# A change to a kernel

A Trainium2 kernel in raw Bass. Each change is traced through the code before it is run; then its result is given, and at the end why.

## The inputs

From the reference program:

~~~python
kernel_name = 'mk_vit_tower_d4_tok_img1024_r4_b042b9'
~~~

The reference program's inputs, by name, type and shape:

~~~text
x: float32 [16, 3, 112, 112]
L0_tok_W1: float32 [768, 256]
L0_tok_b1: float32 [256]
L0_tok_W2: float32 [256, 256]
L0_tok_b2: float32 [256]
L0_attn_Wq: float32 [512, 256]
L0_attn_Wkv_down: float32 [64, 256]
L0_attn_Wk_up: float32 [512, 64]
L0_attn_Wv_up: float32 [512, 64]
L0_attn_Wo: float32 [256, 512]
L0_ffn_Wg: float32 [256, 8]
L0_ffn_Ws1: float32 [256, 512]
L0_ffn_Ws3: float32 [256, 512]
L0_ffn_Ws2: float32 [512, 256]
L0_ffn_We1: float32 [8, 256, 512]
L0_ffn_We3: float32 [8, 256, 512]
L0_ffn_We2: float32 [8, 512, 256]
L1_attn_W1_q: float32 [64, 256]
L1_attn_W2_q: float32 [64, 256]
L1_attn_W1_k: float32 [64, 256]
L1_attn_W2_k: float32 [64, 256]
L1_attn_W_v: float32 [256, 256]
L1_attn_b_v: float32 [256]
L1_attn_W_out: float32 [256, 256]
L1_attn_b_out: float32 [256]
L1_ffn_w1: float32 [1024, 256]
L1_ffn_b1: float32 [1024]
L1_ffn_w2: float32 [256, 1024]
L1_ffn_b2: float32 [256]
L2_attn_Wq: float32 [256, 256]
L2_attn_bq: float32 [256]
L2_attn_Wk: float32 [256, 256]
L2_attn_bk: float32 [256]
L2_attn_Wv: float32 [256, 256]
L2_attn_bv: float32 [256]
L2_attn_Wo: float32 [256, 256]
L2_attn_bo: float32 [256]
L2_attn_conv_w: float32 [16, 16, 3]
L2_attn_conv_b: float32 [16]
L2_ffn_q_proj_w: float32 [128, 256]
L2_ffn_router_w: float32 [48, 128]
L2_ffn_aux_keys: float32 [1024, 128]
L2_ffn_aux_values: float32 [1024, 256]
L2_ffn_reliability_mask: float32 [1024]
L2_ffn_unc_w1: float32 [64, 256]
L2_ffn_unc_b1: float32 [64]
L2_ffn_unc_w2: float32 [1, 64]
L2_ffn_unc_b2: float32 [1]
L2_ffn_gate_w1: float32 []
L2_ffn_gate_bias: float32 []
L3_attn_Wq: float32 [256, 256]
L3_attn_Wk: float32 [256, 256]
L3_attn_Wv: float32 [256, 256]
L3_attn_Wo: float32 [256, 256]
L3_ffn_W_r: float32 [256, 256]
L3_ffn_W_k: float32 [256, 256]
L3_ffn_W_v: float32 [256, 256]
L3_ffn_mu_r: float32 [256]
L3_ffn_mu_k: float32 [256]
~~~

## The kernel

This version passes the check below. Parts that the changes do not touch are left out, as marked.

~~~python
from contextlib import ExitStack
from itertools import zip_longest
import numpy as np
import concourse.bass as bass
from concourse import mybir
ALU = mybir.AluOpType
ACT = mybir.ActivationFunctionType
AX = mybir.AxisListType
F32 = mybir.dt.float32
F16 = mybir.dt.float16
F8 = mybir.dt.float8e4
BF = mybir.dt.bfloat16
U32 = mybir.dt.uint32
P = 128
IMAGES = 16
TOK = 49
SLOT = 64
PAIR = 2
TILES = IMAGES // PAIR
LANES = 2
STEPS = TILES // LANES
VALID = PAIR * TOK
D = 256
DC = D // P
# ... lines 25 to 27 left out
HD = D // HEADS
# ... lines 29 to 33 left out
BIG_D = BIG_HEADS * BIG_HD
BIG_C = BIG_D // P
BIG_PAIRS = BIG_HEADS // 2
RANK = 64
# ... lines 38 to 41 left out
HALF = IMAGES * TOK // 2
# ... lines 43 to 53 left out
QFF = 1024
QC = QFF // P
# ... lines 56 to 58 left out
KPAD = KOUT * BLOCKS + 2
BLOCKS_A = 5
BOT = 128
RD = 48
RDP = 64
SLOTS = 1024
SC = SLOTS // P
UNC = 64
MASKED = -1e30
# ... lines 68 to 73 stand in the diff
    out = ap.unsqueeze(axis)
# ... lines 75 to 82 left out
    def done(self, i, lane):
        return i * LANES + (self.base + lane + 1)
class Own:
    def __init__(self, sem):
        self.sem, self.n = sem, 0
class Chain:
    def __init__(self, eng, own):
        self.eng, self.own = eng, own
    def add(self, ins):
        self.own.n += 1
        ins.then_inc(self.own.sem, 1)
        return self.own.n
    def wait(self, n):
        self.eng.wait_ge(self.own.sem, n)
    def link(self, ins):
        self.wait(self.add(ins))
def lanes(i):
    return range(LANES) if i is not None else ()
# ... lines 101 to 108 left out
def build(nc, a, out):
    with ExitStack() as ctx:
        def sb(name, shape, dt=F32):
            return ctx.enter_context(nc.sbuf_tensor(name, shape, dt))
        def sem(name):
            return ctx.enter_context(nc.semaphore(name))
        ps = ctx.enter_context(nc.psum_tensor("ps", [P, 8, 512], F32))
        def bank(lane, k):
            return ps[:, 4 * lane + k, :]
# ... lines 118 to 122 left out
            def take(self, shape, dt=F32):
                n = int(np.prod(shape[1:]))
                words = n * mybir.dt.size(dt) // 4
                assert self.at + words <= self.size, (self.at, words, self.size)
                v = self.base[0:shape[0], self.at:self.at + words]
                self.at += words
                if dt != self.dt:
                    v = v.bitcast(dt)
                if len(shape) > 2:
                    names = [f"d{k}" for k in range(len(shape) - 1)]
                    v = v.rearrange(f"p ({' '.join(names)}) -> p {' '.join(names)}",
                                    **{k: s for k, s in zip(names, shape[1:])})
                return v
# ... lines 136 to 161 left out
        wd0 = load("big", "big_down", chunked("big_down"))
# ... lines 163 to 180 left out
        qw1 = load("quant", "q_w1", chunked("q_w1"))
        qb1 = load("quant", "q_b1")
# ... lines 183 to 185 left out
        cbq = load("conv", "conv_bq")
        cwk = load("conv", "conv_wk", chunked("conv_wk"))
        cbk = load("conv", "conv_bk")
# ... lines 189 to 198 left out
        mqp = load("memory", "mem_q", chunked("mem_q"))
        mrw = load("memory", "mem_r")
# ... lines 201 to 204 left out
        uw1 = load("memory", "unc_w1", chunked("unc_w1"))
        ub1 = load("memory", "unc_b1", rows("unc_b1"))
# ... lines 207 to 215 left out
        mwk = load("mix", "mix_k", chunked("mix_k"))
        mwv = load("mix", "mix_v", chunked("mix_v"))
        mmu = load("mix", "mix_mu")
        loaded = {g: sem("loaded_" + g) for g in loads}
        def need(eng, group):
            eng.wait_ge(loaded[group], 16 * len(loads[group]))
# ... lines 222 to 225 left out
        half_power = sb("half_power", [P, 1])
# ... lines 227 to 230 left out
        spare_late = sb("spare_late", [P, LANES])
        spare_act = sb("spare_act", [P, LANES])
        xn = sb("xn", [P, LANES, D])
        xT = sb("xT", [P, LANES, DC, P])
# ... lines 235 to 244 left out
        x_slots = nc.dram_tensor("x_slots", [SPILL + 2 * TILES * (P - VALID), D], F32)
        y_slots = nc.dram_tensor("y_slots", [SPILL, D], F32)
        cut = Carver(padded, padded_words)
# ... lines 248 to 256 stand in the diff
        ones_set = sem("ones_set")
        stored = sem("stored")
        def images(ap):
            r = len(ap.shape)
# ... lines 261 to 266 stand in the diff
            return ap.rearrange(f"{names} (b s) -> {names} b s", b=PAIR)
        norm_sems = {k: sem("norm_" + k) for k in ("stats", "veps", "rstd", "xn", "xT_psum", "xT")}
        NORMS = ("big", "experts", "lines", "quant", "conv", "memory", "rope", "mix")
        attention_sems = {k: sem("small_" + k) for k in (
# ... lines 271 to 273 left out
        room_sems = {"room": sem("room")}
        ROOMS = ("big", "lines", "quant", "conv", "memory", "rope", "mix")
        early, late_part = Own(sem("dve_early")), Own(sem("dve_late"))
        own_pool = Own(sem("pool_own"))
        def all_read(dve, room, steps=STEPS):
# ... lines 279 to 298 left out
        def norm_start(dve, s, chain, nxt, into=None):
# ... lines 300 to 305 left out
        def norm_finish(dve, s, nxt, into=None):
# ... lines 307 to 403 left out
            nc.vector.tensor_tensor(h[:, n], h[:, n], src, ALU.add).then_inc(room["room"], 1)
# ... lines 405 to 414 left out
        def tokens_stage():
# ... lines 416 to 459 left out
            def scalar(act, before):
                need(act, "tokens")
                act.wait_ge(zeroed, 5)
                with act.Fori(0, STEPS) as i:
                    for l in range(LANES):
                        act.wait_ge(u_psum, done(i, l))
                        for m in range(DC):
                            last = nc.scalar.activation(images(hid[:, l, m]),
                                                        compact(bank(l, 0)[:, m * VALID:(m + 1) * VALID]),
                                                        ACT.Silu, bias=b1t[:, m:m + 1])
                        last.then_inc(hid_ready, 1)
            def vector(dve, before):
                need(dve, "tokens_out")
                with dve.Fori(0, STEPS) as i:
                    for l in range(LANES):
                        dve.wait_ge(y_psum, done(i, l))
# ... lines 476 to 480 left out
                nc.gpsimd.memset(credit[:], 0.0).then_inc(room_sems["room"], LANES)
            return dict(sync=sync, tensor=tensor, scalar=scalar, vector=vector, gpsimd=gpsimd)
        def big_stage():
            cut = Carver(arena, arena_words)
            cut.take([P, TILES, PC, P])
            q_fold = cut.take([P, DC, BIG_C, 2, RANK])
            o_fold = cut.take([P, BIG_C, D])
            latT = cut.take([P, LANES, P])
# ... lines 489 to 493 left out
            e = {k: sem("big_" + k) for k in (
                "fold_q_psum", "fold_q", "fold_o_psum", "fold_o", "q_psum", "q", "lat_psum", "lat", "latV", "scores",
                "shifted", "probs", "pT_psum", "pT", "o_psum", "on", "oT_psum", "oT", "y_psum")}
            def half(g):
                return slice(SLOT * g, SLOT * (g + 1))
            def tensor(pe, before):
# ... lines 500 to 508 left out
                for m in range(BIG_C):
                    if m == 2:
                        pe.wait_ge(e["fold_q"], 2)
                    for g in range(2):
                        mm = pe.matmul(bank(1 - m // 2, 2 + g)[half(g), (m % 2) * D:(m % 2 + 1) * D],
                                       wv0[half(g), m], wo0[half(g), m], start=True, stop=True)
# ... lines 515 to 523 stand in the diff
                            for g in range(2):
# ... lines 525 to 531 stand in the diff
                    yield
                    for l in lanes(nxt):
                        norm_turn(pe, s, nxt, l)
                    yield
# ... lines 536 to 556 stand in the diff
                    for l in lanes(cur):
                        pe.wait_ge(e["probs"], done(cur, l))
                        flat = probs[:, l].rearrange("p h k -> p (h k)")
                        for m in range(BIG_C):
# ... lines 561 to 583 left out
                    for l in lanes(cur):
# ... lines 585 to 588 left out
                        mm.then_inc(e["y_psum"], 1)
                return rounds(pe, steps, before)
            def scalar(act, before):
# ... lines 592 to 597 left out
                def steps(nxt, cur):
# ... lines 599 to 611 left out
                                             scale=float(BIG_HD) ** -0.5).then_inc(e["probs"], 1)
# ... lines 613 to 620 stand in the diff
                        act.wait_ge(e["pT_psum"], done(cur, l))
                        nc.scalar.copy(pT[:, l], bank(l, 2).rearrange("p (q t) -> p q t", q=BIG_C)
# ... lines 623 to 630 left out
            def vector(dve, before):
# ... lines 632 to 638 left out
                first, second = Chain(dve, early), Chain(dve, late_part)
                def steps(nxt, cur):
# ... lines 641 to 644 left out
                    for l in lanes(cur):
                        dve.wait_ge(e["scores"], done(cur, l))
                        sc = banks(l, 2, 2)[:, :, 0:BIG_C * TOK].rearrange("p g (m k) -> p g m k", m=BIG_C)
                        mx = smax[:, l, 0:BIG_HEADS].rearrange("p (g m) -> p g m", g=2)
                        second.link(nc.vector.tensor_reduce(mx, sc, AX.X, ALU.max))
# ... lines 650 to 658 stand in the diff
                        dve.wait_ge(e["o_psum"], done(cur, l))
                        w = RANK + 1
                        o = banks(l, 2, 2)[:, :, 0:4 * w].rearrange("p g (m d) -> p g m d", m=4)
                        rd = rden[:, l, 0:BIG_HEADS].rearrange("p (g m) -> p g m", g=2)
                        second.link(nc.vector.reciprocal(rd, o[:, :, :, RANK]))
                        nc.vector.tensor_tensor(on[:, l].rearrange("p (m g d) -> p g m d", g=2, m=4),
                                                o[:, :, :, 0:RANK], spread(rd, 3, RANK), ALU.mult
                                                ).then_inc(e["on"], 1)
                    for l in lanes(nxt):
# ... lines 668 to 674 stand in the diff
                        dve.wait_ge(e["y_psum"], done(cur, l))
                        nc.vector.tensor_tensor(h[:, tile_of(cur, l)], h[:, tile_of(cur, l)],
                                                bank(l, 3)[:, 0:D], ALU.add).then_inc(room["room"], 1)
                    if nxt is None:
# ... lines 679 to 684 left out
        def experts_stage():
# ... lines 686 to 724 left out
            e = {k: sem("moe_" + k) for k in (
# ... lines 726 to 739 left out
                sp.wait_ge(room_sems["room"], TILES + LANES)
# ... lines 741 to 922 left out
                nc.vector.tensor_tensor(both[:, 0:TILES], chosen[:, 0], chosen[:, 1], ALU.add).then_inc(e["both"], 1)
# ... lines 924 to 1019 left out
        def lines_stage():
# ... lines 1021 to 1163 left out
            def gpsimd(pool):
                need(pool, "lines")
                chain = Chain(pool, own_pool)
                for i in range(STEPS):
                    norm_powers(pool, s, i)
                    for l in range(LANES):
                        pool.wait_ge(e["qk"], done(i, l))
# ... lines 1171 to 1185 left out
        def quant_stage():
            cut = late
            w8 = cut.take([P, QC, D], F8)
            b16 = cut.take([P, D], F16)
# ... lines 1190 to 1220 stand in the diff
                        mm.then_inc(e["y_psum"], 1)
                return rounds(pe, steps, before)
# ... lines 1223 to 1235 stand in the diff
                        norm_keep(act, s, nxt, l)
                return rounds(act, steps, before)
            def vector(dve, before):
                need(dve, "quant")
                first, second = Chain(dve, early), Chain(dve, late_part)
                def steps(nxt, cur):
                    if nxt is None:
                        all_read(dve, room, steps=STEPS - 1)
                    if nxt == 0:
# ... lines 1245 to 1256 stand in the diff
                        yield
                        yield
                    if nxt == 0:
# ... lines 1260 to 1271 stand in the diff
                    if cur is None:
                        nc.vector.tensor_copy(w8, qw2[:], saturate=False).then_inc(e["w8"], 1)
                        nc.vector.tensor_copy(b16, qb2[:]).then_inc(e["w8"], 1)
                    yield
                    norm_finish(dve, s, nxt)
                    for l in lanes(cur):
                        dve.wait_ge(e["w8"], 2)
                        dve.wait_ge(e["y_psum"], done(cur, l))
# ... lines 1280 to 1289 left out
        def conv_stage():
            v, cut = small_buffers()
            scores, probs, pT = v["scores"], v["probs"], v["pT"]
            kpad = cut.take([P, LANES, DC, PAIR, KPAD])
# ... lines 1294 to 1298 left out
            e = {k: sem("conv_" + k) for k in ("clear", "band", "qk_psum", "qT", "kpad", "kbd_lo", "kbd_hi",
# ... lines 1300 to 1303 left out
            def tensor(pe, before):
                need(pe, "conv")
                def steps(nxt, cur):
# ... lines 1307 to 1319 left out
                    for l in lanes(nxt):
# ... lines 1321 to 1335 stand in the diff
                    for l in lanes(cur):
# ... lines 1337 to 1345 left out
                    yield
# ... lines 1347 to 1353 stand in the diff
                                for c in range(DC):
                                    lhs = kbd(l, c)[:, b, j * KOUT:j * KOUT + KWIN].rearrange("p k h -> p (k h)")
                                    mm = pe.matmul(bank(l, b)[c * SLOT:(c + 1) * SLOT, j * TOK:(j + 1) * TOK],
                                                   lhs, v["qT"][:, l, c, SLOT * b:SLOT * b + TOK],
# ... lines 1358 to 1363 left out
            def scalar(act, before):
                need(act, "conv")
                def steps(nxt, cur):
# ... lines 1367 to 1380 left out
                    for l in lanes(nxt):
                        act.wait_ge(e["clear"], 2)
                        act.wait_ge(e["raw_psum"], done(nxt, l))
                        for b in range(PAIR):
                            last = nc.scalar.copy(raw[:, l, b, :, 0:TOK],
                                                  bank(l, b)[:, 0:BLOCKS * TOK].rearrange("p (j q) -> p j q", j=BLOCKS))
# ... lines 1387 to 1393 stand in the diff
            def vector(dve, before):
# ... lines 1395 to 1403 left out
                first, second = Chain(dve, early), Chain(dve, late_part)
                def steps(nxt, cur):
# ... lines 1406 to 1409 left out
                    for l in lanes(cur):
# ... lines 1411 to 1416 left out
                                spread(spread(cbias[:], 2, KOUT), 1, nb), ALU.add))
# ... lines 1418 to 1433 stand in the diff
                        block_keys(dve, nxt, l, 0, "kbd_lo")
# ... lines 1435 to 1445 left out
            def gpsimd(pool):
                need(pool, "conv")
                pool.wait_ge(norm_sems["stats"], NORMS.index("conv") * TILES)
                nc.gpsimd.memset(kpad, 0.0).then_inc(e["clear"], 1)
# ... lines 1450 to 1455 left out
        def memory_stage():
# ... lines 1457 to 1467 left out
            doubt = cut.take([P, TILES, UNC])
            qT = cut.take([BOT, LANES, VALID])
# ... lines 1470 to 1475 left out
            e = {k: sem("mem_" + k) for k in (
# ... lines 1477 to 1481 left out
            def tensor(pe, before):
                need(pe, "memory")
# ... lines 1484 to 1490 stand in the diff
                                           start=True, stop=True)
                        mm.then_inc(e["scores"], 1)
                    yield
                    if cur is None:
# ... lines 1495 to 1503 left out
                    yield
# ... lines 1505 to 1513 stand in the diff
                    for l in lanes(cur):
                        pe.wait_ge(e["w"], done(cur, l))
                        for c in range(SC):
                            mm = pe.transpose(bank(l, 2 + c // 4)[:, (c % 4) * P:(c % 4 + 1) * P],
# ... lines 1518 to 1527 stand in the diff
                        pe.wait_ge(e["wT_hi"], done(cur, l))
# ... lines 1529 to 1536 left out
            def scalar(act, before):
                need(act, "memory")
                def steps(nxt, cur):
# ... lines 1540 to 1543 left out
                    for l in lanes(cur):
                        act.wait_ge(e["rest"], done(cur, l))
                        nc.scalar.activation(scores[:, l].rearrange("p (g n) -> p g n", g=2), banks(l, 2, 2), ACT.Exp,
                                             bias=lowest[:, l:l + 1])
# ... lines 1548 to 1559 left out
                nc.scalar.activation(flat(logvar), flat(logvar), ACT.Ln, bias=one[:, 0:1]).then_inc(e["logvar"], 1)
                nc.scalar.activation(doubt, doubt, ACT.Gelu).then_inc(e["doubt"], 1)
                act.wait_ge(e["learned"], 1)
                nc.scalar.activation(learned, learned, ACT.Sigmoid, bias=scalars[:, 0:1]).then_inc(e["trust"], 1)
# ... lines 1564 to 1566 left out
            def vector(dve, before):
                need(dve, "memory")
                first, second = Chain(dve, early), Chain(dve, late_part)
                def steps(nxt, cur):
# ... lines 1571 to 1586 left out
                    if nxt == 0:
                        for l in lanes(nxt):
                            norm_apply(dve, s, nxt, l)
                        norm_stats(dve, s, first, nxt + 1)
                    yield
                    for l in lanes(cur):
                        dve.wait_ge(e["exps"], done(cur, l))
                        nc.vector.scalar_tensor_tensor(out=scores[:, l], in0=rest[:, l], scalar=0.5 * MASKED,
# ... lines 1595 to 1613 stand in the diff
                    if nxt is not None:
                        first.wait(n)
                        first.add(nc.vector.memset(spare[:], 0.0))
                    for l in lanes(nxt):
                        n = first.add(nc.vector.bn_aggr(spread_mv[:, l], stat[:, l]))
                    if nxt is not None:
                        first.wait(n)
# ... lines 1621 to 1637 left out
                dve.wait_ge(e["doubt"], 1)
                chain.link(nc.vector.tensor_tensor(doubt, doubt, spread(uw2[:], 1, TILES), ALU.mult))
                nc.vector.tensor_reduce(learned, doubt, AX.X, ALU.add).then_inc(e["learned"], 1)
# ... lines 1641 to 1663 left out
        def rope_stage():
# ... lines 1665 to 1750 left out
            def vector(dve, before):
                need(dve, "rope")
                clear_probs(dve, probs)
                first, second = Chain(dve, early), Chain(dve, late_part)
                def steps(nxt, cur):
# ... lines 1756 to 1768 left out
                    for l in lanes(nxt):
                        dve.wait_ge(e["qk_psum"], done(nxt, l))
                        qk = bank(l, 1).rearrange("p (h d) -> p h d", d=HD)
# ... lines 1772 to 1799 left out
        def mix_stage():
# ... lines 1801 to 1804 left out
            cut.at = second_words
# ... lines 1806 to 1812 stand in the diff
            e = {k: sem("mix_" + k) for k in ("shifted", "r", "k", "r_psum", "k_psum", "opened", "kact",
                                              "v_psum", "positive", "h")}
            def mu(ap, side):
                return spread(spread(ap[:, side * DC:(side + 1) * DC], 2, PAIR), 3, TOK)
            def blocks(ap):
                return ap.rearrange("p (c b) k -> p c b k", b=PAIR)
            def sync(sp):
                with sp.Fori(0, STEPS) as i:
                    for l in range(LANES):
                        for b in range(PAIR):
                            sp.wait_ge(e["h"], done(i, l))
                            sp.dma_start(out[i * (LANES * PAIR) + (PAIR * l + b)],
                                         h[SLOT * b:SLOT * b + TOK, tile_of(i, l)]).then_inc(stored, 16)
                sp.wait_ge(stored, 16 * IMAGES)
# ... lines 1827 to 1840 stand in the diff
                            mm = pe.matmul(bank(l, 2)[:, 0:D], mixed[:, l, 0, c], mwr[:, c],
# ... lines 1842 to 1844 left out
# ... lines 1845 to 1854 stand in the diff
            def scalar(act, before):
                def steps(nxt, cur):
                    for l in lanes(nxt):
                        act.wait_ge(s["xT_psum"], s.done(nxt, l))
# ... lines 1859 to 1871 stand in the diff
            def vector(dve, before):
# ... lines 1873 to 1876 left out
                first = Chain(dve, early)
                def steps(nxt, cur):
# ... lines 1879 to 1881 left out
                    for l in lanes(nxt):
                        dve.wait_ge(e["shifted"], done(nxt, l))
                        for side, name in ((1, "k"), (0, "r")):
# ... lines 1885 to 1888 left out
                            nc.vector.tensor_tensor(images(mixed[:, l, side]), blocks(now[:, l, side]),
                                                    blocks(earlier[:, l, side]), ALU.add).then_inc(e[name], 1)
# ... lines 1891 to 1956 left out
    up = np.stack([np.concatenate([t["L0_ffn_We1"], t["L0_ffn_Ws1"][None]]),
                   np.concatenate([t["L0_ffn_We3"], t["L0_ffn_Ws3"][None]])], 1)
# ... lines 1959 to 2036 left out
~~~

## The check

Each version is built for the chip and then run in the instruction-level simulator with its race detector on. The run must end, and the outputs must be finite and agree with the reference within bounds. A version can fail by a data race, a semaphore race, a deadlock, NaN or inf, wrong values, a read of memory that it has not written, or a refusal by the build. The simulator fills memory that was never written with NaN and refuses most reads of bytes that still belong to an earlier tile.

## Change 1, to the kernel above

~~~diff
--- before.py
+++ after.py
@@ -68,6 +68,8 @@
 EPS = 1e-5
 def done(i, lane):
     return i * LANES + (lane + 1)
+def after(i):
+    return i + 1
 def tile_of(i, lane):
     return i * LANES + lane
 def spread(ap, axis, n):
@@ -248,9 +250,10 @@
         rqT = cut.take([P, LANES, P])
         hq = cut.take([P, LANES, QC, P], F8)
         mixed = cut.take([P, LANES, 2, DC, P])
-        q0T = mixed.rearrange("p l j c t -> p l (j c) t")
+        q0T = mixed.rearrange("p l j c t -> p (l j c t)").rearrange("p (m l t) -> p m l t", m=BIG_C, l=LANES)
         kact = cut.take([P, LANES, DC, P])
         hid = kact
+        kact2 = kact.rearrange("p l c t -> p (l c) t").rearrange("p (c l) t -> p c l t", l=LANES)
         shifted = cut.take([P, LANES, DC * PAIR, SLOT + 1])
         zeros = cut.take([P, HALF])
         zeroed = sem("zeroed")
@@ -261,6 +264,10 @@
             names = " ".join(f"x{k}" for k in range(r - 1))
             v = ap.rearrange(f"{names} (b s) -> {names} b s", b=PAIR)
             return v[(slice(None),) * r + (slice(0, TOK),)]
+        def both_lanes(ap):
+            return ap.rearrange("p l (b s) -> p l b s", b=PAIR)[:, :, :, 0:TOK]
+        def all_images(ap):
+            return ap.rearrange("p (l b s) -> p l b s", l=LANES, b=PAIR)
         def compact(ap):
             r = len(ap.shape)
             names = " ".join(f"x{k}" for k in range(r - 1))
@@ -515,9 +522,10 @@
                     if m % 2 == 1:
                         mm.then_inc(e["fold_o_psum"], 1)
                 def steps(nxt, cur):
-                    for l in lanes(cur):
-                        pe.wait_ge(e["q"], done(cur, l))
-                        pe.wait_ge(e["lat"], done(cur, l))
+                    if cur is not None:
+                        pe.wait_ge(e["q"], done(cur, LANES - 1))
+                        pe.wait_ge(e["lat"], after(cur))
+                    for l in lanes(cur):
                         pe.wait_ge(e["latV"], done(cur, l))
                         pe.wait_ge(room["room"], room.done(cur, l))
                         for m in range(BIG_C):
@@ -525,7 +533,7 @@
                                 for b in range(PAIR):
                                     mm = pe.matmul(
                                         bank(l, 2 + g)[half(b), m * TOK:(m + 1) * TOK],
-                                        q0T[half(g), l, m, half(b)],
+                                        q0T[half(g), m, l, half(b)],
                                         latT[half(g), l, SLOT * b:SLOT * b + TOK],
                                         start=True, stop=True)
                         mm.then_inc(e["scores"], 1)
@@ -536,21 +544,25 @@
                     yield
                     if cur is None:
                         pe.wait_ge(e["fold_q"], 2)
-                    for l in lanes(nxt):
-                        pe.wait_ge(s["xT"], s.done(nxt, l))
+                    if nxt is not None:
+                        pe.wait_ge(s["xT"], s.done(nxt, LANES - 1))
                         for c in range(DC):
-                            pe.matmul(compact(bank(l, 1)[:, 0:VALID]), wd0[:, c], images(xT[:, l, c]),
+                            pe.matmul(all_images(bank(0, 1)[:, 0:LANES * VALID]), wd0[:, c], both_lanes(xT[:, :, c]),
                                       start=(c == 0), stop=(c == DC - 1))
+                    for l in lanes(nxt):
                         for c in range(DC):
-                            mm = pe.matmul(bank(l, 1)[:, P:P + RANK], xT[:, l, c], wd0[:, c, 0:RANK],
+                            mm = pe.matmul(bank(l, 1)[:, 256:256 + RANK], xT[:, l, c], wd0[:, c, 0:RANK],
                                            start=(c == 0), stop=(c == DC - 1))
                         mm.then_inc(e["lat_psum"], 1)
+                    if nxt is not None:
+                        n = LANES * VALID
                         for m in range(BIG_C):
                             for c in range(DC):
-                                mm = pe.matmul(compact(bank(l, 0)[:, m * VALID:(m + 1) * VALID]),
-                                               q_fold[:, c, m].rearrange("p g r -> p (g r)"), images(xT[:, l, c]),
+                                mm = pe.matmul(all_images(bank(m // 2, 0)[:, m % 2 * n:(m % 2 + 1) * n]),
+                                               q_fold[:, c, m].rearrange("p g r -> p (g r)"), both_lanes(xT[:, :, c]),
                                                start=(c == 0), stop=(c == DC - 1))
-                        mm.then_inc(e["q_psum"], 1)
+                            if m % 2 == 1:
+                                mm.then_inc(e["q_psum"], 1)
                     if cur is None:
                         pe.wait_ge(e["fold_o"], 4)
                     yield
@@ -613,8 +625,8 @@
                     yield
                     for l in lanes(nxt):
                         act.wait_ge(e["q_psum"], done(nxt, l))
-                        nc.scalar.copy(images(q0T[:, l]),
-                                       compact(bank(l, 0)[:, 0:BIG_C * VALID].rearrange("p (m t) -> p m t", m=BIG_C))
+                        nc.scalar.copy(q0T[:, 2 * l:2 * l + 2].rearrange("p m l (b s) -> p m (l b) s", b=PAIR)[:, :, :, 0:TOK],
+                                       bank(l, 0)[:, 0:2 * LANES * VALID].rearrange("p (m q s) -> p m q s", m=2, s=TOK)
                                        ).then_inc(e["q"], 1)
                     yield
                     for l in lanes(cur):
@@ -650,9 +662,9 @@
                         nc.vector.tensor_tensor(probs[:, l, :, 0:TOK].rearrange("p (m g) k -> p g m k", g=2), sc,
                                                 spread(mx, 3, TOK), ALU.subtract).then_inc(e["shifted"], 1)
                     yield
-                    for l in lanes(nxt):
-                        dve.wait_ge(e["lat_psum"], done(nxt, l))
-                        nc.vector.tensor_copy(images(latT[:, l]), compact(bank(l, 1)[:, 0:VALID])
+                    if nxt is not None:
+                        dve.wait_ge(e["lat_psum"], done(nxt, LANES - 1))
+                        nc.vector.tensor_copy(both_lanes(latT), all_images(bank(0, 1)[:, 0:LANES * VALID])
                                               ).then_inc(e["lat"], 1)
                     yield
                     for l in lanes(cur):
@@ -668,7 +680,7 @@
                         for b in range(PAIR):
                             for g in range(2):
                                 last = nc.vector.tensor_copy(latV[SLOT * g:SLOT * g + TOK, l, b, 0:RANK],
-                                                             bank(l, 1)[SLOT * b:SLOT * b + TOK, P:P + RANK])
+                                                             bank(l, 1)[SLOT * b:SLOT * b + TOK, 256:256 + RANK])
                         last.then_inc(e["latV"], 1)
                     norm_finish(dve, s, nxt)
                     for l in lanes(cur):
@@ -1190,31 +1202,35 @@
             y16 = cut.take([P, LANES, D], F16)
             s = Shared(norm_sems, NORMS.index("quant"))
             room = Shared(room_sems, ROOMS.index("quant"))
-            e = {k: sem("quant_" + k) for k in ("up_lo", "up_hi", "h_lo", "h_hi", "w8", "y_psum")}
-            QH = QC // 2
+            e = {k: sem("quant_" + k) for k in ("up", "h_lo", "h_hi", "w8", "y_psum")}
+            BANKS = 4
+            PER = QC // BANKS
+            N = LANES * VALID
+            def up_bank(k):
+                return bank(k // 2, 1 + k % 2)
+            def relu_from(m):
+                return all_images(up_bank(m // PER)[:, m % PER * N:(m % PER + 1) * N])
             def tensor(pe, before):
                 need(pe, "quant")
                 def steps(nxt, cur):
-                    for l in lanes(cur):
-                        pe.wait_ge(s["xT"], s.done(cur, l))
+                    if cur is not None:
+                        pe.wait_ge(s["xT"], s.done(cur, LANES - 1))
                         for m in range(QC):
-                            if m == QH:
-                                pe.wait_ge(room["room"], room.done(cur, l))
                             for c in range(DC):
-                                mm = pe.matmul(compact(bank(l, 1 + m // QH)[:, (m % QH) * VALID:(m % QH + 1) * VALID]),
-                                               qw1[:, c, m * P:(m + 1) * P], images(xT[:, l, c]),
+                                mm = pe.matmul(relu_from(m), qw1[:, c, m * P:(m + 1) * P], both_lanes(xT[:, :, c]),
                                                start=(c == 0), stop=(c == DC - 1))
-                            if m == QH - 1:
-                                mm.then_inc(e["up_lo"], 1)
-                        mm.then_inc(e["up_hi"], 1)
+                            if m % PER == PER - 1:
+                                mm.then_inc(e["up"], 1)
+                        pe.wait_ge(room["room"], room.done(cur, LANES - 1))
                     yield
                     for l in lanes(nxt):
                         norm_turn(pe, s, nxt, l)
                     yield
-                    for l in lanes(cur):
+                    if cur is not None:
                         pe.wait_ge(e["w8"], 2)
-                        pe.wait_ge(e["h_lo"], done(cur, l))
-                        pe.wait_ge(e["h_hi"], done(cur, l))
+                        pe.wait_ge(e["h_lo"], done(cur, 1))
+                        pe.wait_ge(e["h_hi"], done(cur, 1))
+                    for l in lanes(cur):
                         for m in range(QC):
                             mm = pe.matmul(bank(l, 3)[:, 0:D], hq[:, l, m], w8[:, m],
                                            start=(m == 0), stop=(m == QC - 1))
@@ -1223,13 +1239,12 @@
             def scalar(act, before):
                 need(act, "quant")
                 def steps(nxt, cur):
-                    for l in lanes(cur):
-                        act.wait_ge(e["up_lo"], done(cur, l))
-                        nc.scalar.copy(spare_act[:, l:l + 1], half_power[:, 0:1])
-                        for m in range(QH):
-                            last = nc.scalar.activation(images(hq[:, l, m]),
-                                                        compact(bank(l, 1)[:, m * VALID:(m + 1) * VALID]),
-                                                        ACT.Relu, bias=qb1[:, m:m + 1], saturate=False)
+                    for k in range(2) if cur is not None else ():
+                        act.wait_ge(e["up"], BANKS * cur + 2 * k + 1)
+                        nc.scalar.copy(spare_act[:, k:k + 1], half_power[:, 0:1])
+                        for m in range(2 * k * PER, (2 * k + 1) * PER):
+                            last = nc.scalar.activation(both_lanes(hq[:, :, m]), relu_from(m), ACT.Relu,
+                                                        bias=qb1[:, m:m + 1], saturate=False)
                         last.then_inc(e["h_lo"], 1)
                     yield
                     for l in lanes(nxt):
@@ -1245,12 +1260,11 @@
                         norm_stats(dve, s, first, nxt)
                     else:
                         norm_start(dve, s, first, nxt)
-                    for l in lanes(cur)[:1]:
-                        dve.wait_ge(e["up_hi"], done(cur, l))
-                        nc.vector.memset(spare_late[:, l:l + 1], 0.0)
-                        for m in range(QH, QC):
-                            last = nc.vector.tensor_scalar(images(hq[:, l, m]),
-                                                           compact(bank(l, 2)[:, (m - QH) * VALID:(m - QH + 1) * VALID]),
+                    if cur is not None:
+                        dve.wait_ge(e["up"], BANKS * cur + 2)
+                        nc.vector.memset(spare_late[:, 0:1], 0.0)
+                        for m in range(1 * PER, 2 * PER):
+                            last = nc.vector.tensor_scalar(both_lanes(hq[:, :, m]), relu_from(m),
                                                            qb1[:, m:m + 1], 0.0, ALU.add, ALU.max, saturate=False)
                         last.then_inc(e["h_hi"], 1)
                     if cur is None:
@@ -1260,12 +1274,11 @@
                         for l in lanes(nxt):
                             norm_apply(dve, s, nxt, l)
                         norm_stats(dve, s, first, nxt + 1)
-                    for l in lanes(cur)[1:]:
-                        dve.wait_ge(e["up_hi"], done(cur, l))
-                        nc.vector.memset(spare_late[:, l:l + 1], 0.0)
-                        for m in range(QH, QC):
-                            last = nc.vector.tensor_scalar(images(hq[:, l, m]),
-                                                           compact(bank(l, 2)[:, (m - QH) * VALID:(m - QH + 1) * VALID]),
+                    if cur is not None:
+                        dve.wait_ge(e["up"], BANKS * cur + 4)
+                        nc.vector.memset(spare_late[:, 1:2], 0.0)
+                        for m in range(3 * PER, 4 * PER):
+                            last = nc.vector.tensor_scalar(both_lanes(hq[:, :, m]), relu_from(m),
                                                            qb1[:, m:m + 1], 0.0, ALU.add, ALU.max, saturate=False)
                         last.then_inc(e["h_hi"], 1)
                     yield
@@ -1321,15 +1334,16 @@
                         norm_turn(pe, s, nxt, l)
                     yield
                     yield
-                    for l in lanes(nxt):
-                        pe.wait_ge(s["xT"], s.done(nxt, l))
+                    if nxt is not None:
+                        n = LANES * VALID
+                        pe.wait_ge(s["xT"], s.done(nxt, LANES - 1))
                         for side, w in ((1, cwk), (0, cwq)):
                             for m in range(DC):
                                 for c in range(DC):
-                                    mm = pe.matmul(compact(bank(l, 1)[:, (2 * side + m) * VALID:(2 * side + m + 1) * VALID]),
-                                                   w[:, c, m * P:(m + 1) * P], images(xT[:, l, c]),
+                                    mm = pe.matmul(all_images(bank(1 - side, 1)[:, m * n:(m + 1) * n]),
+                                                   w[:, c, m * P:(m + 1) * P], both_lanes(xT[:, :, c]),
                                                    start=(c == 0), stop=(c == DC - 1))
-                        mm.then_inc(e["qk_psum"], 1)
+                            mm.then_inc(e["qk_psum"], 1)
                     for l in lanes(nxt)[:1]:
                         values(pe, t, cwv, nxt, l)
                     yield
@@ -1347,7 +1361,7 @@
                     for l in lanes(nxt):
                         pe.wait_ge(e["kbd_lo"], done(nxt, l))
                         pe.wait_ge(e["kbd_hi"], done(nxt, l))
-                        pe.wait_ge(e["qT"], done(nxt, l))
+                        pe.wait_ge(e["qT"], after(nxt))
                         pe.wait_ge(t["v"], t.done(nxt, l))
                         for b in range(PAIR):
                             for j in range(BLOCKS):
@@ -1387,7 +1401,7 @@
                         last.then_inc(e["raw"], 1)
                 return rounds(act, steps, before)
             def block_keys(eng, i, l, c, name):
-                eng.wait_ge(e["kpad"], done(i, l))
+                eng.wait_ge(e["kpad"], after(i))
                 (nc.vector if name == "kbd_lo" else nc.gpsimd).tensor_tensor(
                     kbd(l, c), spread(kpad[:, l, c], 3, HPC), spread(spread(head_mask[:], 1, KPAD), 1, PAIR),
                     ALU.mult).then_inc(e[name], 1)
@@ -1418,16 +1432,18 @@
                         second.wait(n)
                         softmax_shift(dve, t, second, scores[:, l, :, 0:TOK], probs[:, l, :, 0:TOK], cur, l)
                     yield
-                    for l in lanes(nxt):
-                        dve.wait_ge(e["qk_psum"], done(nxt, l))
+                    if nxt is not None:
+                        dve.wait_ge(e["qk_psum"], done(nxt, 0))
                         dve.wait_ge(e["clear"], 2)
-                        qk = bank(l, 1)[:, 0:4 * VALID].rearrange("p (m b k) -> p m b k", m=4, b=PAIR)
+                        k, q = (bank(z, 1)[:, 0:2 * LANES * VALID].rearrange("p (m l b k) -> p m l b k", m=DC, l=LANES, b=PAIR)
+                                for z in range(2))
                         for c in range(DC):
-                            last = nc.vector.tensor_scalar(kpad[:, l, c, :, 1:TOK + 1], qk[:, DC + c], cbk[:, c:c + 1],
+                            last = nc.vector.tensor_scalar(kpad[:, :, c, :, 1:TOK + 1], k[:, c], cbk[:, c:c + 1],
                                                            None, ALU.add)
                         last.then_inc(e["kpad"], 1)
+                        dve.wait_ge(e["qk_psum"], done(nxt, 1))
                         for c in range(DC):
-                            last = nc.vector.tensor_scalar(images(v["qT"][:, l, c]), qk[:, c], cbq[:, c:c + 1],
+                            last = nc.vector.tensor_scalar(images(v["qT"][:, :, c]), q[:, c], cbq[:, c:c + 1],
                                                            float(HD) ** -0.5, ALU.add, ALU.mult)
                         last.then_inc(e["qT"], 1)
                     for l in lanes(nxt):
@@ -1484,7 +1500,7 @@
                 pe.wait_ge(ones_set, 1)
                 def steps(nxt, cur):
                     for l in lanes(cur):
-                        pe.wait_ge(e["rq"], done(cur, l))
+                        pe.wait_ge(e["rq"], after(cur))
                         pe.wait_ge(room["room"], room.done(cur, l))
                         for k in range(2):
                             mm = pe.matmul(bank(l, 2 + k), rqT[0:RDP + 1, l], rkT[:, k * 512:(k + 1) * 512],
@@ -1505,9 +1521,11 @@
                     for l in lanes(nxt):
                         pe.wait_ge(s["xT"], s.done(nxt, l))
                         for c in range(DC):
-                            pe.matmul(bank(l, 1)[:, P:P + UNC], xT[:, l, c], uw1[:, c], start=(c == 0), stop=(c == DC - 1))
+                            mm = pe.matmul(bank(l, 1)[:, 256:256 + UNC], xT[:, l, c], uw1[:, c],
+                                           start=(c == 0), stop=(c == DC - 1))
+                    if nxt is not None:
                         for c in range(DC):
-                            mm = pe.matmul(compact(bank(l, 1)[:, 0:VALID]), mqp[:, c], images(xT[:, l, c]),
+                            mm = pe.matmul(all_images(bank(0, 1)[:, 0:LANES * VALID]), mqp[:, c], both_lanes(xT[:, :, c]),
                                            start=(c == 0), stop=(c == DC - 1))
                         mm.then_inc(e["q_psum"], 1)
                     yield
@@ -1518,10 +1536,10 @@
                                               scores[:, l, c * P:(c + 1) * P], ident[:])
                         mm.then_inc(e["wT_psum"], 1)
                     yield
-                    for l in lanes(nxt):
-                        pe.wait_ge(e["q"], done(nxt, l))
-                        pe.matmul(bank(l, 0)[0:RDP, 0:VALID], mrw[:], qT[:, l], start=True, stop=True
-                                  ).then_inc(e["rq_psum"], 1)
+                    if nxt is not None:
+                        pe.wait_ge(e["q"], after(nxt))
+                        pe.matmul(bank(0, 0)[0:RDP, 0:LANES * VALID], mrw[:], qT.rearrange("p l t -> p (l t)"),
+                                  start=True, stop=True).then_inc(e["rq_psum"], 1)
                     yield
                     for l in lanes(cur):
                         pe.wait_ge(e["wT_lo"], done(cur, l))
@@ -1595,19 +1613,22 @@
                                                        in1=scores[:, l], op0=ALU.is_lt, op1=ALU.mult
                                                        ).then_inc(e["w"], 1)
                     yield
-                    for l in lanes(nxt):
-                        dve.wait_ge(e["q_psum"], done(nxt, l))
-                        first.add(nc.vector.tensor_tensor(doubt[:, tile_of(nxt, l)], bank(l, 1)[:, P:P + UNC], ub1[:], ALU.add))
-                        nc.vector.tensor_copy(qT[:, l], bank(l, 1)[:, 0:VALID]).then_inc(e["q"], 1)
+                    if nxt is not None:
+                        dve.wait_ge(e["q_psum"], after(nxt))
+                        nc.vector.tensor_copy(qT.rearrange("p l t -> p (l t)"), bank(0, 1)[:, 0:LANES * VALID]
+                                              ).then_inc(e["q"], 1)
+                    for l in lanes(nxt):
+                        first.add(nc.vector.tensor_tensor(doubt[:, tile_of(nxt, l)], bank(l, 1)[:, 256:256 + UNC], ub1[:], ALU.add))
                     yield
                     for l in lanes(cur):
                         dve.wait_ge(e["wT_psum"], done(cur, l))
                         nc.vector.tensor_copy(wT[:, l, 4:8], bank(l, 3).rearrange("p (c t) -> p c t", c=4)
                                               ).then_inc(e["wT_hi"], 1)
                     yield
-                    for l in lanes(nxt):
-                        dve.wait_ge(e["rq_psum"], done(nxt, l))
-                        nc.vector.tensor_copy(images(rqT[0:RDP, l]), compact(bank(l, 0)[0:RDP, 0:VALID])).then_inc(e["rq"], 1)
+                    if nxt is not None:
+                        dve.wait_ge(e["rq_psum"], after(nxt))
+                        nc.vector.tensor_copy(both_lanes(rqT[0:RDP]), all_images(bank(0, 0)[0:RDP, 0:LANES * VALID])
+                                              ).then_inc(e["rq"], 1)
                     for l in lanes(nxt):
                         dve.wait_ge(s["xn"], s.done(nxt, l))
                         n = first.add(nc.vector.bn_stats(stat[:, l], xn[:, l]))
@@ -1806,7 +1827,7 @@
             now = cut.take([P, LANES, 2, DC * PAIR, TOK])
             earlier = cut.take([P, LANES, 2, DC * PAIR, TOK])
             opened = cut.take([P, LANES, D])
-            positive = cut.take([P, LANES, DC, VALID])
+            positive = cut.take([P, DC, LANES * VALID])
             gained = cut.take([P, LANES, D])
             s = Shared(norm_sems, NORMS.index("mix"))
             room = Shared(room_sems, ROOMS.index("mix"))
@@ -1827,14 +1848,16 @@
             def tensor(pe, before):
                 need(pe, "mix")
                 def steps(nxt, cur):
-                    for l in lanes(cur):
-                        pe.wait_ge(e["k"], done(cur, l))
+                    if cur is not None:
+                        n = LANES * VALID
+                        pe.wait_ge(e["k"], done(cur, LANES - 1))
                         for m in range(DC):
                             for c in range(DC):
-                                mm = pe.matmul(compact(bank(l, 1)[:, m * VALID:(m + 1) * VALID]),
-                                               mwk[:, c, m * P:(m + 1) * P], images(mixed[:, l, 1, c]),
+                                mm = pe.matmul(all_images(bank(0, 1)[:, m * n:(m + 1) * n]),
+                                               mwk[:, c, m * P:(m + 1) * P], both_lanes(mixed[:, :, 1, c]),
                                                start=(c == 0), stop=(c == DC - 1))
                         mm.then_inc(e["k_psum"], 1)
+                    for l in lanes(cur):
                         pe.wait_ge(e["r"], done(cur, l))
                         pe.wait_ge(room["room"], room.done(cur, l))
                         for c in range(DC):
@@ -1845,10 +1868,11 @@
                     for l in lanes(nxt):
                         norm_turn(pe, s, nxt, l)
                     yield
-                    for l in lanes(cur):
-                        pe.wait_ge(e["kact"], done(cur, l))
+                    if cur is not None:
+                        pe.wait_ge(e["kact"], after(cur))
+                    for l in lanes(cur):
                         for c in range(DC):
-                            mm = pe.matmul(bank(l, 3)[:, 0:D], kact[:, l, c], mwv[:, c],
+                            mm = pe.matmul(bank(l, 3)[:, 0:D], kact2[:, c, l], mwv[:, c],
                                            start=(c == 0), stop=(c == DC - 1))
                         mm.then_inc(e["v_psum"], 1)
                 return rounds(pe, steps, before)
@@ -1859,13 +1883,15 @@
                         nc.scalar.copy(shifted[:, l, :, 1:], bank(l, 0)[:, 0:D].rearrange("p (q t) -> p q t", t=SLOT)
                                        ).then_inc(e["shifted"], 1)
                     yield
-                    for l in lanes(cur):
-                        act.wait_ge(e["k_psum"], done(cur, l))
-                        nc.scalar.activation(positive[:, l], bank(l, 1)[:, 0:DC * VALID].rearrange("p (c t) -> p c t", c=DC),
+                    if cur is not None:
+                        act.wait_ge(e["k_psum"], after(cur))
+                        nc.scalar.activation(positive, bank(0, 1)[:, 0:DC * LANES * VALID].rearrange("p (c t) -> p c t", c=DC),
                                              ACT.Relu).then_inc(e["positive"], 1)
-                        act.wait_ge(e["positive"], done(cur, l))
-                        nc.scalar.activation(images(kact[:, l]), compact(positive[:, l]), ACT.Square
+                        act.wait_ge(e["positive"], after(cur))
+                        nc.scalar.activation(kact2.rearrange("p c l (b s) -> p c (l b) s", b=PAIR)[:, :, :, 0:TOK],
+                                             positive.rearrange("p c (q s) -> p c q s", s=TOK), ACT.Square
                                              ).then_inc(e["kact"], 1)
+                    for l in lanes(cur):
                         act.wait_ge(e["r_psum"], done(cur, l))
                         nc.scalar.activation(opened[:, l], bank(l, 2)[:, 0:D], ACT.Sigmoid).then_inc(e["opened"], 1)
                 return rounds(act, steps, before)
~~~

### Trace

**Step 1. Hunks in order.**
- `after(i)` gives i + 1, one increment a round.
- `q0T` becomes a [P, m, l, t] view of `mixed`; `kact2` is a [P, c, l, t] view of `kact`; `both_lanes` and `all_images` are new.
- big: latent into bank(0,1)[0:196], value latent at 256:320, q into bank(m//2,0); `q` copy, `lat`, `latV`.
- quant: four banks `up_bank(k)`, one semaphore `up`, room wait moved.
- conv: k into bank(0,1), q into bank(1,1); `kpad` and `qT` once a round.
- memory: uncertainty at 256:320, q in bank(0,1), rq in bank(0,0); `q`, `rq` once a round.
- mix: k in bank(0,1), `positive` reshaped, `kact2` read and written.

**Step 2. Views and sizes.** `mixed` holds 2·2·2·128 = 1024 words per partition. The fold code's `1 - m // 2` with m//2 in 0..1 gives BIG_C = 4, and 4·2·128 = 1024. `kact` is 2·2·128 = 512, as is (c l) t. The bytes are the same and every 128-word block has its pads at 49..63 and 113..127 in either view, so pads kept by the old layout stay pads in the new. `positive` is 2·196 = 392, against 2·2·98 = 392. No arena growth.

LANES·VALID = 196; two groups make 392 of 512 columns. The fixed offset 256 lies beyond 196 and ends at 320. Each matmul has N = 196 in one bank. `both_lanes` yields p, l, b, s: partition plus three dims, and the all-image side merges to 196 columns. The 4-D layout holds it.

**Step 3. big, values.** For m = 1 the inc makes `q_psum` 2i+1, for m = 3 2i+2. ScalarE lane l waits 2i+l+1, reads bank(l,0)[0:392] and writes `q0T[:, 2l:2l+2]`. Source order is m, then l, b, s; destination is m, (l b), s, with strides 128 and 64, which merge. Scores read `q0T[half(g), m, l, half(b)]`, after `q` at 2·cur+2, so both halves are in.

`lat_psum` is raised per lane after the 256:320 matmuls; the latent matmul stands before both. VectorE waits 2i+2 and then reads bank(0,1). A second `start` in bank(0,1) clears bits, not data, and the first group is closed by then (the Trainium skill, PSUM page). Does PE write bank(0,1) while VectorE reads it? Following PE writes go to bank(0,0) and bank(1,0).

**Step 4. big, reuse.** Next round's norm transposes follow PE's wait on `q` 2·cur+2, so bank(0,0) and bank(1,0) have been read. The next latent write to bank(0,1) follows `lat` after(cur) and `latV` for both lanes. At cur = 0: q ≥ 2, lat ≥ 1; at cur = 3: q ≥ 8, lat ≥ 4, which four increments reach. `latT` and `q0T` are rewritten only after new psum increments, which PE issues after the scores that read them; matmuls complete in order.

**Step 5. quant counts.** QC = 8, BANKS = 4, PER = 2. k = 0,1,2,3 are banks (0,1), (0,2), (1,1), (1,2). After m = 1,3,5,7 `up` is 4c+1..4c+4. ScalarE waits 4c+1 (m 0,1) and 4c+3 (m 4,5); VectorE 4c+2 (m 2,3) and 4c+4 (m 6,7). All eight slices are written for both lanes. `h_lo` and `h_hi` rise twice a round; PE waits 2c+2 on each: 2, 4, 6, 8. The engines never share a bank. Reuse: y matmuls, and hence the next `up` writes, come after both waits. `hq` is rewritten only after new `up` values, behind the y matmuls.

**Step 6. quant, moved room wait.** Formerly `if m == QH: pe.wait_ge(room...)` stood before bank(l,2); now banks (0,2) and (1,2) are written first. Is any reader of bank(l,2) still open? Within quant, `h_hi` orders the reads, and y uses bank(l,3), written after the new wait. At cur = 0 the preceding user is the lines stage. Its residual add is last on VectorE, and quant's `norm_apply` for round 0 may stand ahead of it, so `xT` would not order that add. If its source is in bank(l,3), as y is in big and quant, nothing conflicts; if in bank(l,2), this is a race. The lines PSUM code is left out, so this remains open. The old placement is some reason for doubt; mix's similar wait before bank(l,2) has its own cause, since ScalarE reads r after `kact` is raised.

Deadlock? The old code also waited for room.done(cur, 1) before this yield, so no new dependency on a later VectorE item arises.

**Step 7. conv.** side 1 is k into bank(0,1), `qk_psum` 2i+1; side 0 is q into bank(1,1), 2i+2. VectorE's `k, q` are bank(0,1), bank(1,1), with waits 2i+1 and 2i+2. `kpad[:, :, c, :, 1:50]` is p, l, b, 49 against k[:, c] of the same shape. `block_keys` on VectorE and GpSimd wait after(i), met by the one `kpad` increment. The raw matmuls wait kbd_lo, kbd_hi and `qT` before writing bank(l,0) and bank(l,1), so k and q were read. Next round's `kpad` write follows a `qk_psum` that PE raises after those kbd waits. The bank of `values` is not printed; its order on PE after the projections is unchanged.

**Step 8. memory.** Both uncertainty groups precede the q matmul that raises `q_psum` to i+1, so VectorE's later reads of bank(0,1) and bank(1,1) at 256:320 are fed. The order is now reversed: the `qT` copy raises `q` first, then `doubt` reads bank(l,1). Can PE overwrite bank(l,1) before those reads? PE's next such write is next round, after `pe.wait_ge(e["rq"], after(cur))`. The rqT copy that raises `rq` stands after the doubt reads on VectorE's strict FIFO, whose next op starts after the pipe drains. That wait closes it, including the round with cur None.

rq writes bank(0,0)[0:64, 0:196] after `q`, whose producer followed both xT waits. The copy into rqT rows 0..63 leaves row 64. The next norm transposes come after the `rq` wait. `qT` merges contiguously to 196.

**Step 9. mix.** PE waits `k` 2c+2, raised by VectorE for both lanes, and raises `k_psum` to c+1. Relu writes `positive`, whose wait c+1 precedes Square. Square maps (l b) s from 196 columns into kact2[:, c, l]; PE reads kact2[:, c, l]. The next k write to bank(0,1) is behind `kact` after(cur). New `mixed` data wait on `shifted`, whose transposes PE issues after both k and r matmuls. Room waits before bank(l,2) remain.

Does `opened` moving behind both lanes' activations stall anything? k needs nothing from r, and the r matmuls wait only for `r` and `room`. No cycle.

**Step 10. Weighing.** All printed counts and mappings agree. The riskiest new access is quant's first write of bank(0,2) ahead of room; `h_hi` closes it inside the stage, while the lines hand-over rests on y being in bank 3. The other notable one, memory's reordered `doubt` read, is closed by `rq`. The forecast is a pass, with a data race at quant's entry as the main alternative.

Verdict before the run: it passes the check (chance of passing: 77 in 100).

### Result

The version failed with a data race.

~~~text
PsumBankConflict: PSUM bank conflict (core 0): DVE READ(ps) and the earlier PE WRITE(ps) both use PSUM bank 2, partitions 0-31, and nothing orders them: the earlier instruction is PE instruction #1277 and engine DVE is only synchronized with PE instructions through #1267.
Prior Instruction I-3610 :  PE Matmult out=[dt.float32@ps_set+1220:[[4096, 128], [1, 196]]] in=[dt.float32@xT_set+128:[[512, 128], [256, 2], [64, 2], [1, 49]], dt.float32@experts_set+1408:[[24576, 128], [1, 128]]] start_tensor_calc=False stop_tensor_calc=True tile_size=(128, 128) tile_position=(0, 0)  update:S[quant_up]++1
Current Instruction I-7088 : DVE TensorTensor wait:S[small_y_psum]>=7 out=[dt.float32@y_set:[[512, 128], [1, 256]]] in=[dt.float32@ps_set+1024:[[4096, 128], [1, 256]], dt.float32@common_set+1792:[[3072, 128], [1, 256]]] op=AluOpType.add  update:S[dve_late]++1
~~~

## Trying a fix

Step 6 left this race open. Offset 1220 is bank(0,2), column 196: quant's `m` = 3 write. DVE's read at 1024, behind `small_y_psum` >= 7, is likely lines' last lane-0 residual. The moved room wait must precede each lane's bank 2.

~~~diff
--- before.py
+++ after.py
@@ -1217,4 +1217,6 @@
                         pe.wait_ge(s["xT"], s.done(cur, LANES - 1))
                         for m in range(QC):
+                            if m % (2 * PER) == PER:
+                                pe.wait_ge(room["room"], room.done(cur, m // (2 * PER)))
                             for c in range(DC):
                                 mm = pe.matmul(relu_from(m), qw1[:, c, m * P:(m + 1) * P], both_lanes(xT[:, :, c]),
@@ -1222,5 +1224,4 @@
                             if m % PER == PER - 1:
                                 mm.then_inc(e["up"], 1)
-                        pe.wait_ge(room["room"], room.done(cur, LANES - 1))
                     yield
                     for l in lanes(nxt):
~~~

With PER = 2 the waits stand at m = 2 for lane 0 and m = 6 for lane 1, before bank(0,2) and bank(1,2). The lane 1 wait also precedes the y matmuls, so the old wait is redundant. The adds awaited should precede quant's `up` waits on VectorE, as with the original placement, so a deadlock is unlikely. Conv, memory and mix follow the point of failure, and a fault there could still show. Chance of passing: 85 in 100.

The patched version passed the check.

The run bears out that the `room` waits at m = 2 and m = 6 close the race with no deadlock; the patched version was not run on a chip. This cures the fault. Given up is the filling of later slices ahead of `room`. The "residual" of the cause is inexact: the reader named adds into `y_set` and raises `dve_late`; placing it in lines is a guess at left-out lines.

## Why change 1 failed

The wait must precede the first overwrite of the bank it guards. The rule comes from the code and the message. Before the change `if m == QH:` put the `room` wait immediately before each lane's first `bank(l, 2)` write; quant's `xT` wait does not order the read that the message names and so could not stand in for it.

On a chip y could be overwritten before it is read, and the Trainium skill's PSUM page gives a TensorE write against a VectorE read in one bank and quadrant as `PSUM_COLLISION` with wrong data, so harm is possible there (not run).

The trace in hindsight. Step 6 reached the right place and the right condition: "if in bank(l,2), this is a race". It then leaned on "as y is in big and quant", which is an analogy between stages, and step 10 made that the basis of a pass. It also took the residual add as the reader of the bank, while the message names an add into `y_set` that raises `dve_late` and not `room`.

The removed lines argued the other way. Old quant let m below QH write `bank(l, 1)` without that lane's wait and placed it exactly at `m == QH`, where `bank(l, 2)` begins. A guard meant only for `bank(l, 3)` would have fitted after the loop. Mix also waits for `room` just before `bank(l, 2)`. Step 6 set that aside with a separate cause, ScalarE's read of r. That may hold inside mix, but it does not rule out that the same wait also guards `bank(l, 2)` against the stage before.

Step 8 also overstates: VectorE's next op need not start after the pipe drains, since the Trainium skill's VectorE page says one that is not held starts earlier. No run faulted that hand-over; the patched version keeps it and passes.

To carry over. When a change moves a wait past matmuls or remaps their PSUM banks, list each bank's first write in a round, the first round of the stage included, and require before it a wait that is ordered after the other engines' last earlier use of that bank. Where the old wait stood between two banks, take the second bank as still being read until a line shows otherwise.
